# A change to a kernel

A Trainium2 kernel in Tile for eight cores. Each change is traced through the code before it is run; then its result is given, and at the end why.

## The inputs

From the reference program:

~~~python
kernel_name = 'mk_xattn_ffn_d1_seqx_r2_0ca223'
~~~

The reference program's inputs, by name, type and shape, before any split over the cores:

~~~text
x: bfloat16 [4, 1024, 1024]
ctx_1024: bfloat16 [4, 1024, 512]
L0_xattn_in_proj_w: bfloat16 [1024, 512]
L0_xattn_conv_w: bfloat16 [1024, 4]
L0_xattn_conv_b: bfloat16 [1024]
L0_xattn_x_proj_w: bfloat16 [64, 1024]
L0_xattn_dt_proj_w: bfloat16 [1024, 32]
L0_xattn_dt_proj_b: bfloat16 [1024]
L0_xattn_A_log: bfloat16 [1024, 16]
L0_xattn_D: bfloat16 [1024]
L0_ffn_W_base: bfloat16 [1024, 1024]
L0_ffn_b_base: bfloat16 [1024]
L0_ffn_W_router: bfloat16 [8, 1024]
L0_ffn_A_w: bfloat16 [8, 8, 1024]
L0_ffn_B_w: bfloat16 [8, 1024, 8]
~~~

## The kernel

This version passes the check below. Parts that the changes do not touch are left out, as marked.

~~~python
from contextlib import ExitStack
from concourse import mybir, bass
from concourse.libnrt import PhysicalAddress, get_dma_mask_from_physical, logical_to_physical_core_id
AF = mybir.ActivationFunctionType
ALU = mybir.AluOpType
ET = mybir.EngineType
bf = mybir.dt.bfloat16
f32 = mybir.dt.float32
CHUNKS = [512, 256, 256]
STARTS = [0, 512, 768]
L = 1024
P = 128
def input_shard_spec():
    b = ("core_a", "core_b")
    return {
        "x": (b, None, None),
        "ctx_1024": (b, None, None),
        "L0_xattn_in_proj_w": ("hbm", None),
        "L0_xattn_conv_w": ("hbm", None),
        "L0_xattn_conv_b": ("hbm",),
        "L0_xattn_x_proj_w": (None, "hbm"),
        "L0_xattn_dt_proj_w": ("hbm", None),
# ... lines 23 to 26 left out
def kernel(tc, ins, outs):
    with ExitStack() as ctx:
        _body(ctx, tc, ins, outs)
def _body(ctx, tc, ins, outs):
# ... lines 31 to 33 left out
    NCH = len(CHUNKS)
    TM = max(CHUNKS)
# ... lines 36 to 45 left out
    p2 = ctx.enter_context(tc.sbuf_pool(name="p2", bufs=2))
    psd = ctx.enter_context(tc.psum_pool(name="psd", bufs=2))
    psy = ctx.enter_context(tc.psum_pool(name="psy", bufs=2))
    psm = ctx.enter_context(tc.psum_pool(name="psm", bufs=2))
    def mm(out, lhsT, rhs, start, stop):
        nc.tensor.matmul(out, lhsT=lhsT, rhs=rhs, start=start, stop=stop, skip_group_check=True)
    wz = ph.tile([P, 512], bf, name="wz", tag="h")
    nc.vector.memset(wz[:], 0.0)
    wact = cst.tile([P, 2], f32, name="wact")
    nc.vector.memset(wact[:], 0.0)
    def pe_warm(n):
        wp = psm.tile([P, 512], f32, name="wp", tag="m")
        for _ in range(n):
            mm(wp[:], wz[:, 0:P], wz[:], True, True)
    def pe_dummy(n):
        wp = psm.tile([P, 512], f32, name="wd", tag="m")
        for _ in range(n):
            mm(wp[:, 0:256], wz[:, 0:P], wz[:, 0:256], True, True)
    def act_table(func):
        nc.scalar.activation(out=wact[:, 1:2], in_=wact[:, 0:1], func=func)
    ident = cst.tile([P, P], bf, name="ident")
# ... lines 67 to 69 left out
    ones = cst.tile([P, P], bf, name="ones")
    nc.vector.memset(ones[:], 1.0 / 1024.0)
    mhalf = cst.tile([P, 1], f32, name="mhalf")
    nc.vector.memset(mhalf[:], -0.5)
    al16 = cst.tile([P, 4, 16], bf, name="al16")
    nc.scalar.dma_start(out=al16[:], in_=ins["L0_xattn_A_log"][:, :].rearrange("(j p) n -> p j n", p=P))
    ipn = ph.tile([P, 4, 512], bf, name="ipn", tag="h")
    nc.sync.dma_start(out=ipn[:], in_=ins["L0_xattn_in_proj_w"][:, :].rearrange("(j p) d -> p j d", p=P))
    ctxT = pw.tile([P, 8, L], bf, name="ctxT", tag="wt")
    ctxn = [ph.tile([P, 4, 512], bf, name="ctxn0", tag="h"), ctxT[:, 4:6, :].rearrange("p a (b c) -> p (a b) c", c=512)]
    def ctx_load(g, n=1):
        nc.sync.dma_start(out=ctxn[g // 2][:, (g % 2) * 2:(g % 2) * 2 + 2 * n, :],
                          in_=ins["ctx_1024"][0, g * 256:(g + n) * 256, :].rearrange("(j p) d -> p j d", p=P))
    ctx_load(0)
    cw16 = cst.tile([P, 4, 4], bf, name="cw16")
    nc.sync.dma_start(out=cw16[:], in_=ins["L0_xattn_conv_w"][:, :].rearrange("(j p) k -> p j k", p=P))
    ctx_load(1)
    Bw = cst.tile([66, 1024], bf, name="Bw")
    dl = cst.tile([P, 4, L], bf, name="dl")
    cbd, half = dl[:, 2, 512:1024].rearrange("p (j e) -> p j e", e=P), dl[:, 3, 512:768]
    nc.vector.memset(half, 0.5)
    cb16 = cst.tile([P, 4], bf, name="cb16")
    nc.sync.dma_start(out=cb16[:], in_=ins["L0_xattn_conv_b"][:].rearrange("(j p) -> p j", p=P))
    xpn = p2.tile([64, 512], bf, name="xpn", tag="ot")
    nc.sync.dma_start(out=xpn[:], in_=ins["L0_xattn_x_proj_w"][:, :])
    dtn = cst.tile([P, 4, 32], bf, name="dtn")
    nc.sync.dma_start(out=dtn[:], in_=ins["L0_xattn_dt_proj_w"][:, :].rearrange("(j p) r -> p j r", p=P))
    db16 = cst.tile([P, 4], bf, name="db16")
    nc.sync.dma_start(out=db16[:], in_=ins["L0_xattn_dt_proj_b"][:].rearrange("(j p) -> p j", p=P))
    D16 = cst.tile([P, 4], bf, name="D16")
    nc.sync.dma_start(out=D16[:], in_=ins["L0_xattn_D"][:].rearrange("(j p) -> p j", p=P))
    sz = cst.tile([P, 4, L], bf, name="sz")
# ... lines 102 to 104 left out
    ZR = P * 2048
    ZMAP = [0, 0, 0, 0, 0, 1, 2, 3]
    zer = ctxT[:, 6:8, :].rearrange("p a b -> p (a b)")
    def z_clear():
        nc.gpsimd.memset(zer, 0.0)
    zreg = [nc.dram_tensor(f"zt{i}", [ZR + 2048], bf) for i in range(4)]
    zts = [zreg[k] for k in ZMAP]
    cds = nc.dram_tensor("cds", [16, L], bf)
    def zfill(i):
        nc.sync.dma_start(out=zreg[i][0:ZR].rearrange("(p f) -> p f", p=P), in_=zer)
    xnat = cst.tile([P, 4, 1024], bf, name="xnat")
    blk = 0
    blkof = {}
    for c in range(NCH):
        nb = CHUNKS[c] // 256
        for k in range(nb):
            blkof[(c, k)] = blk
            blk += 1
    def xnat_load(c, k):
        r0 = STARTS[c] + k * 128
        rows = bass.ds(hs * (CHUNKS[c] // 2) + r0, 128)
        b = blkof[(c, k)]
        nc.sync.dma_start(out=xnat[:, b, 0:512], in_=x[0, rows, bass.ds(hs * 512, 512)])
        nc.sync.dma_start(out=xnat[:, b, 512:1024], in_=x[0, rows, bass.ds(hn * 512, 512)])
    cbf = cst.tile([P, 4], f32, name="cbf")
    dbf = cst.tile([P, 4], f32, name="dbf")
    def casts():
        nc.vector.tensor_copy(out=cbf[:], in_=cb16[:])
        nc.vector.tensor_copy(out=dbf[:], in_=db16[:])
    Af = cst.tile([P, 4, 16], f32, name="Af")
    def a_prep():
        nc.scalar.activation(out=Af[:], in_=al16[:], func=AF.Exp)
        nc.vector.tensor_scalar(out=Af[:], in0=Af[:], scalar1=-1.0, scalar2=None, op0=ALU.mult)
    def evac(eng, out, in_):
        if eng == "A":
            nc.scalar.activation(out=out, in_=in_, func=AF.Copy)
        else:
            nc.vector.tensor_copy(out=out, in_=in_)
    nc.vector.tensor_scalar(out=cw16[:], in0=cw16[:], scalar1=0.5, scalar2=None, op0=ALU.mult)
    cdg = cst.tile([P, 16, P], bf, name="cdg")
# ... lines 145 to 148 left out
    Ddg = cst.tile([P, 4, P], bf, name="Ddg")
    nc.gpsimd.affine_select(out=Ddg[:], in_=D16[:].unsqueeze(2).to_broadcast([P, 4, P]),
                            pattern=[[0, 4], [1, P]], compare_op=ALU.is_equal, fill=0.0, base=0, channel_multiplier=-1)
    ipT = cst.tile([P, 4, 512], bf, name="ipT")
    def ip_tr():
        pts = [psm.tile([P, 512], bf, name="pti", tag="m") for _ in range(2)] + [psy.tile([P, 512], bf, name="pti", tag="y") for _ in range(2)]
        for dk in range(4):
            for j in range(4):
                nc.tensor.transpose(pts[dk][:, j * P:(j + 1) * P], ipn[:, j, dk * P:(dk + 1) * P], ident[:])
            evac("A" if dk % 2 else "D", ipT[:, dk, :], pts[dk][:])
    def ctx_tr(g, e0, e1, pool=psm, tag="m"):
        for d2 in range(2):
            pt = pool.tile([P, 2, 2, P], bf, name="pt2", tag=tag)
            for d in range(2):
                dk = d2 * 2 + d
                for j in range(2):
                    nc.tensor.transpose(pt[:, d, j, :], ctxn[g // 2][:, (g % 2) * 2 + j, dk * P:(dk + 1) * P], ident[:])
            evac(e1 if d2 else e0, ctxT[:, d2 * 2:d2 * 2 + 2, g * 256:(g + 1) * 256], pt[:].rearrange("p d j t -> p d (j t)"))
    xpT = cst.tile([P, 4, 64], bf, name="xpT")
    dtT = cst.tile([32, 512], bf, name="dtT")
    def small_tr():
        pt = psm.tile([P, 4, 64], bf, name="pt3", tag="m")
        for j in range(4):
            nc.tensor.transpose(pt[:, j, :], xpn[:, j * P:(j + 1) * P], ident[0:64, 0:64])
        evac("A", xpT[:], pt[:])
        pt = psm.tile([32, 512], bf, name="pt4", tag="m")
        for j in range(4):
            nc.tensor.transpose(pt[:, j * P:(j + 1) * P], dtn[:, j, :], ident[:])
        evac("A", dtT[:], pt[:])
    zst = cst.tile([P, 4, 2, 6], f32, name="zst")
    zmv = cst.tile([P, 4, 2], f32, name="zmv")
    zrs = cst.tile([P, 4], f32, name="zrs")
    znb = cst.tile([P, 4], f32, name="znb")
    def z_stats(js):
        for j in js:
            for k in range(2):
                nc.vector.bn_stats(out=zst[:, j, k, :], in_=sz[:, j, k * 512:(k + 1) * 512])
            nc.vector.bn_aggr(out=zmv[:, j, :], in_=zst[:, j, :, :])
    def z_fin():
        nc.vector.tensor_scalar(out=zrs[:], in0=zmv[:, :, 1], scalar1=1e-5, scalar2=None, op0=ALU.add)
        nc.gpsimd.tensor_tensor(out=zrs[:], in0=zrs[:], in1=mhalf[:, 0:1].to_broadcast([P, 4]), op=ALU.pow)
    def z_fin2():
        nc.vector.scalar_tensor_tensor(out=znb[:], in0=zmv[:, :, 0], scalar=-1.0, in1=zrs[:], op0=ALU.mult, op1=ALU.mult)
    def z_silu(js):
        for j in js:
            nc.scalar.activation(out=sz[:, j, :], in_=sz[:, j, :], func=AF.Silu, scale=zrs[:, j:j + 1], bias=znb[:, j:j + 1])
    xdr = cst.tile([64, L], bf, name="xdr")
    ya = [cst.tile([P, 4, CHUNKS[c] // 2], bf, name=f"ya{c}") for c in range(NCH)]
    gat = nc.dram_tensor("gat", [4, L, 1024], bf)
    WTH = {}
    def wt_alloc():
        WTH["w"] = WT = pw.tile([P, 8, 1098], bf, name="WT", tag="wt")
        nc.gpsimd.memset(WT[:, :, 1096:1097], -1.0 / 1024.0)
        nc.gpsimd.memset(WT[:, :, 1097:1098], 1.0 / 1024.0)
    CSb = cst.tile([P, 72], f32, name="CSb")
    nsend = 2 * sum(c // 256 for c in CHUNKS)
# ... lines 205 to 210 left out
    def dest(arm, peer):
        me = arm.logical % 8
        dphys = logical_to_physical_core_id(arm.logical - me + peer, arm.node_id_4 & 1, trn_type="TRN2")
        dpa = PhysicalAddress.from_phys(dphys)
        return dict(pid=dpa.pnc, routing_id=dpa.rid, dma_engine_mask=get_dma_mask_from_physical(arm.pa.phys, dphys))
    S = [dict() for _ in range(NCH)]
    u = cst.tile([P, 4, L], bf, name="u")
    xT = cst.tile([P, 8, 512], bf, name="xT")
    XI, XD, DU, DG = {}, {}, {}, {}
    def fe_alloc(g):
        XI[g] = xin = ph.tile([P, 4, 515], bf, name="xin", tag="h")
        if g == 0:
            nc.gpsimd.memset(xin[:, :, 0:3], 0.0)
        else:
            nc.gpsimd.tensor_copy(out=xin[:, :, 0:3], in_=halo[:])
    HL = cst.tile([P, 4, 16], bf, name="HL")
    HL0 = cst.tile([P, 16], bf, name="HL0")
    halo = cst.tile([P, 4, 3], bf, name="halo")
    def fe_in(g, o, N, ets, engs):
        c0 = g * 512
        for et in ets:
            pi = psm.tile([P, N], f32, name="pi", tag="m")
            for dk in range(4):
                mm(pi[:], ipT[:, dk, et * P:(et + 1) * P], ctxT[:, dk, c0 + o:c0 + o + N], dk == 0, dk == 3)
            evac(engs[et % 2], XI[g][:, et, 3 + o:3 + o + N], pi[:])
    IN = {}
    def fe_in0(hf, q, pool, tag, eng=None):
        o = hf * 256
        t = pool.tile([P, 2, 256], f32, name="pi0", tag=tag)
        for e in range(2):
            et = q * 2 + e
            for dk in range(4):
                mm(t[:, e, :], ipT[:, dk, et * P:(et + 1) * P], ctxT[:, dk, o:o + 256], dk == 0 and e == 0, False)
        IN[hf, q] = t
        if eng:
            fe_in0e(hf, q, eng)
    def fe_in0e(hf, q, eng):
        o = hf * 256
        evac(eng, XI[0][:, q * 2:q * 2 + 2, 3 + o:259 + o], IN[hf, q][:])
    TH = {}
    def fe_conv0(hf, q):
        o = hf * 256
        TH[hf, q] = t = psy.tile([P, 2, 256], f32, name="pv0", tag="y")
        for e in range(2):
            et = q * 2 + e
            mm(t[:, e, :], cbd[:, et, :], half, e == 0, False)
            for k in range(4):
                mm(t[:, e, :], cdg[:, et * 4 + k, :], XI[0][:, et, o + k:o + k + 256], False, False)
    def th_alloc():
        TH["t"] = pa.tile([P, 4, 2, 256], f32, name="th", tag="a")
    def fe_tanh0(hf, q):
        nc.scalar.activation(out=TH["t"][:, hf * 2 + q, :, :], in_=TH[hf, q][:], func=AF.Tanh)
    def fe_u0(hf, q):
        o = hf * 256
        nc.vector.scalar_tensor_tensor(out=u[:, q * 2:q * 2 + 2, o:o + 256], in0=TH["t"][:, hf * 2 + q, :, :], scalar=1.0,
                                       in1=TH[hf, q][:], op0=ALU.add, op1=ALU.mult)
    def fe_dt0(hf, pool, tag):
        o = hf * 256
        tiles = [pool.tile([P, 2, 256], f32, name="pd0", tag=tag) for _ in range(2)]
        for et in range(4):
            pd = tiles[et // 2][:, et % 2, :]
            mm(pd, dtT[:, et * P:(et + 1) * P], XD[0][0:32, o:o + 256], et % 2 == 0, False)
            mm(pd, dtT[:, et * P:(et + 1) * P], xdr[0:32, o:o + 256], False, False)
        for et in range(4):
            nc.scalar.activation(out=dl[:, et, o:o + 256], in_=tiles[et // 2][:, et % 2, :], func=AF.Softplus, bias=dbf[:, et:et + 1])
    def fe_halo():
        nc.gpsimd.tensor_copy(out=halo[:], in_=XI[0][:, :, 512:515])
    PV = {}
    def fe_conv_pe(g, ets):
        for et in ets:
            PV[et] = pv = psm.tile([P, 512], f32, name="pv", tag="m")
            for k in range(4):
                mm(pv[:], cdg[:, et * 4 + k, :], XI[g][:, et, k:k + 512], k == 0, k == 3)
    def fe_conv_act(g, ets):
        c0 = g * 512
        for et in ets:
            nc.scalar.activation(out=u[:, et, c0:c0 + 512], in_=PV[et][:], func=AF.Silu, scale=2.0, bias=cbf[:, et:et + 1])
    def fe_xd(g, o, N, eng, pool=psm, tag="m"):
        c0 = g * 512 + o
        px = pool.tile([64, N], f32, name="px", tag=tag)
        for et in range(4):
            mm(px[:], xpT[:, et, :], u[:, et, c0:c0 + N], et == 0, et == 3)
        if g not in XD:
            XD[g] = p2.tile([64, 512], bf, name="xd", tag="xd", bufs=1)
        evac(eng, XD[g][:, o:o + N], px[:])
    def fe_send(g, o, N, si):
        c0 = g * 512 + o
        for arm in tc.SwitchCoreId([ET.Pool], n=256):
            me = arm.logical % 8
            cc.remote_dma(xdr[:, c0:c0 + N], XD[g][:, o:o + N], remote_sem=sem_x[si], **dest(arm, me ^ 1))
    def fe_recv(g, o, N, si):
        c0 = g * 512 + o
        cc.wait_inc(sem_x[si], 16, acquire=[xdr[:, c0:c0 + N]])
    def fe_bsum(g, o=0, N=512):
        c0 = g * 512 + o
        nc.vector.tensor_tensor(out=xdr[32:64, c0:c0 + N], in0=XD[g][32:64, o:o + N], in1=xdr[32:64, c0:c0 + N], op=ALU.add)
    def fe_cst(g, o=0, N=512):
        c0 = g * 512 + o
        nc.sync.dma_start(out=cds[:, c0:c0 + N], in_=xdr[48:64, c0:c0 + N])
    def fe_c0(hf):
        o = hf * 256
        if hf == 0:
            S[0]["Cb"] = pc.tile([P, 16, 512], bf, name="Cb", tag="Cb0")
        for n in range(0, 16, 8):
            nc.sync.dma_start(out=S[0]["Cb"][:, n:n + 8, o:o + 256], in_=cds[n:n + 8, o:o + 256].unsqueeze(0).to_broadcast([P, 8, 256]))
    def fe_c(cs):
        for c in cs:
            T, cc0 = CHUNKS[c], STARTS[c]
            S[c]["Cb"] = Cb = pc.tile([P, 16, T], bf, name="Cb", tag=["Cb0", "Cb1", "Cb0"][c])
            q = 2048 // T
            for n in range(0, 16, q):
                nc.sync.dma_start(out=Cb[:, n:n + q, :], in_=cds[n:n + q, cc0:cc0 + T].unsqueeze(0).to_broadcast([P, q, T]))
    def fe_bdma(js):
        for j in js:
            dst = zts[j][0:P * 2049].rearrange("(p f) -> p f", f=2049)[:, 0:2048].rearrange("p (n t) -> n p t", t=P)[:, :, 0]
            nc.sync.dma_start(out=dst, in_=xdr[32:48, j * P:(j + 1) * P])
    def fe_bload(js):
        for j in js:
            DG[j] = dg = pc.tile([P, 2048], bf, name="dg", tag=f"dg{j % 6}")
            nc.sync.dma_start(out=dg[:], in_=zts[j][0:ZR].rearrange("(p f) -> p f", p=P))
    def fe_bt(hf):
        pb = psm.tile([P, 2, 64], f32, name="pb", tag="m")
        for j in range(2):
            o = (hf * 2 + j) * P
            mm(pb[:, j, :], XD[0][:, o:o + P], ident[0:64, 0:64], j == 0, False)
            mm(pb[:, j, :], xdr[:, o:o + P], ident[0:64, 0:64], False, True)
        XD["BT", hf] = BT = p2.tile([P, 2, 16], bf, name="BT", tag="BT")
        nc.vector.tensor_copy(out=BT[:], in_=pb[:, :, 32:48])
        for j in range(2):
            DG[hf * 2 + j] = pc.tile([P, 2048], bf, name="dg", tag=f"dg{hf * 2 + j}")
    def fe_bsel(hf, n, w):
        BT = XD["BT", hf]
        for j in range(2):
            nc.gpsimd.affine_select(out=DG[hf * 2 + j][:, n * P:(n + w) * P].rearrange("p (n t) -> p n t", t=P),
                                    in_=BT[:, j, n:n + w].unsqueeze(2).to_broadcast([P, w, P]),
                                    pattern=[[0, w], [1, P]], compare_op=ALU.is_equal, fill=0.0, base=0, channel_multiplier=-1)
    def fe_dt_pe(g, ets):
        c0 = g * 512
        for et in ets:
            PV[et] = pd = psm.tile([P, 512], f32, name="pd", tag="m")
            mm(pd[:], dtT[:, et * P:(et + 1) * P], XD[g][0:32, :], True, False)
            mm(pd[:], dtT[:, et * P:(et + 1) * P], xdr[0:32, c0:c0 + 512], False, True)
    def fe_dt_act(g, ets):
        c0 = g * 512
        for et in ets:
            nc.scalar.activation(out=dl[:, et, c0:c0 + 512], in_=PV[et][:], func=AF.Softplus, bias=dbf[:, et:et + 1])
    def fe_du(g, o, N, ets=range(4)):
        c0 = g * 512 + o
        if g not in DU:
            DU[g] = ph.tile([P, 4, 512], bf, name="du", tag="h")
        for et in ets:
            nc.vector.tensor_tensor(out=DU[g][:, et, o:o + N], in0=dl[:, et, c0:c0 + N], in1=u[:, et, c0:c0 + N], op=ALU.mult)
    def fe_xT(g, j0, eng, ets=range(4)):
        n = len(ets)
        pt = psm.tile([P, 2, n * P], bf, name="ptx", tag="m")
        for j in range(2):
            for k, et in enumerate(ets):
                nc.tensor.transpose(pt[:, j, k * P:(k + 1) * P], DU[g][:, et, (j0 + j) * P:(j0 + j + 1) * P], ident[:])
        evac(eng, xT[:, g * 4 + j0:g * 4 + j0 + 2, ets[0] * P:(ets[0] + n) * P], pt[:])
    def fe_ac(c):
        if c > 0:
            c0 = STARTS[c]
            S[c]["ac"] = ac = p2.tile([P, 4, 16], f32, name="ac", tag="ac")
            nc.vector.tensor_tensor(out=ac[:], in0=Af[:], in1=dl[:, :, c0:c0 + 1].to_broadcast([P, 4, 16]), op=ALU.mult)
            nc.scalar.activation(out=ac[:], in_=ac[:], func=AF.Exp)
    def sc_alloc(c):
        S[c]["yg"] = pw.tile([P, 2, 4, CHUNKS[c] // 2], bf, name="yg", tag=f"yg{c}")
    PIECES = []
# ... lines 379 to 384 left out
    NP = len(PIECES)
    AT, HT, HP, PY = {}, {}, {}, {}
    def p_clear(i):
        if i >= NP:
            return
        c, et, n0, nn, t0, T = PIECES[i]
        AT[i] = pa.tile([P, nn, T], f32, name="a", tag="a")
        nc.gpsimd.memset(AT[i][:, :, 0:1], 0.0)
    def p_exp(i, a=0, b=16):
        if i >= NP:
            return
        c, et, n0, nn, t0, T = PIECES[i]
        for n in range(a, min(b, nn)):
            nc.scalar.activation(out=AT[i][:, n, 1:T], in_=dl[:, et, t0 + 1:t0 + T], func=AF.Exp, scale=Af[:, et, n0 + n:n0 + n + 1])
    def hp_tile(t, et):
        if (t, et) not in HP:
            HP[(t, et)] = p2.tile([P, 16], bf, name="hp", tag="hp", bufs=6)
        return HP[(t, et)]
    def p_carry(i):
        c, et, n0, nn, t0, T = PIECES[i]
        t1 = t0 + T
        if t1 == L:
            return
        last = HT[i][:, :, T - 1:T]
        if t1 == 256:
            nc.vector.tensor_copy(out=HL0[:, n0:n0 + nn].unsqueeze(2), in_=last)
        elif i >= HL_FROM:
            hp = hp_tile(t1, et)
            nc.vector.tensor_tensor(out=hp[:, n0:n0 + nn].unsqueeze(2), in0=S[c + 1]["ac"][:, et, n0:n0 + nn].unsqueeze(2),
                                    in1=last, op=ALU.mult)
        else:
            nc.vector.tensor_copy(out=HL[:, et, n0:n0 + nn].unsqueeze(2), in_=last)
    def p_late0():
        ac = p2.tile([P, 16], f32, name="ac0", tag="ac0", bufs=1)
        nc.vector.tensor_tensor(out=ac[:], in0=Af[:, 0, :], in1=dl[:, 0, 256:257].to_broadcast([P, 16]), op=ALU.mult)
        nc.scalar.activation(out=ac[:], in_=ac[:], func=AF.Exp)
        return ac
    def p_late0b(ac):
        nc.vector.tensor_tensor(out=hp_tile(256, 0)[:], in0=ac[:], in1=HL0[:], op=ALU.mult)
    def p_late_carry():
        for et in range((HL_FROM + 3) // 4):
            n1 = min(16, (HL_FROM - et * 4) * 4)
            nc.vector.tensor_tensor(out=hp_tile(512, et)[:, 0:n1], in0=S[1]["ac"][:, et, 0:n1], in1=HL[:, et, 0:n1], op=ALU.mult)
    DB = {}
    def p_scan(i, hf):
        p_db(i, hf)
        p_ts(i, hf)
    def p_db(i, hf):
        c, et, n0, nn, t0, T = PIECES[i]
        nb, hn_, per = T // P, nn // 2, 512 // T
        if hf == 0:
            HT[i] = ph.tile([P, nn, T], bf, name="h", tag="h")
        DB[i, hf] = db = psd.tile([P, hn_, T], f32, name="db", tag="db")
        for b in range(2):
            nA = n0 + hf * hn_ + b * per
            for j in range(nb):
                mm(db[:, b * per:(b + 1) * per, j * P:(j + 1) * P], xT[:, t0 // P + j, et * P:(et + 1) * P],
                   DG[t0 // P + j][:, nA * P:(nA + per) * P], j == 0, False)
            if t0 > 0:
                mm(db[:, b * per:(b + 1) * per, 0:1], ident[:], HP[(t0, et)][:, nA:nA + per].unsqueeze(2), False, True)
    def p_ts(i, hf):
        c, et, n0, nn, t0, T = PIECES[i]
        hn_, db = nn // 2, DB[i, hf]
        nc.vector.tensor_tensor_scan(
            out=HT[i][:, hf * hn_:(hf + 1) * hn_, :].rearrange("p n t -> p (n t)"),
            data0=AT[i][:, hf * hn_:(hf + 1) * hn_, :].rearrange("p n t -> p (n t)"),
            data1=db[:].rearrange("p n t -> p (n t)"), initial=0.0, op0=ALU.mult, op1=ALU.add)
    def p_mul(i, hf=None):
        c, et, n0, nn, t0, T = PIECES[i]
        a, b = (0, nn) if hf is None else (hf * nn // 2, (hf + 1) * nn // 2)
        h = HT[i]
        eng = nc.gpsimd if hf is None else nc.vector
        eng.tensor_tensor(out=h[:, a:b, :], in0=h[:, a:b, :], in1=S[c]["Cb"][:, n0 + a:n0 + b, t0 - STARTS[c]:t0 - STARTS[c] + T], op=ALU.mult)
    def p_sum(i):
        if not 0 <= i < NP:
            return
        c, et, n0, nn, t0, T = PIECES[i]
        if n0 == 0:
            PY[(t0, et)] = py = psy.tile([P, T], f32, name="py", tag="y")
            mm(py[:], Ddg[:, et, :], u[:, et, t0:t0 + T], True, False)
        py = PY[(t0, et)]
        for n in range(nn):
            mm(py[:], ident[:], HT[i][:, n, :], False, n0 + n == 15)
    def gate_aps(i):
        c, et, n0, nn, t0, T = PIECES[i]
        h = CHUNKS[c] // 2
        a0, a1 = (t0 - STARTS[c]) // h, (t0 - STARTS[c] + T) // h
        return (S[c]["yg"][:, a0:a1, et, :], PY[(t0, et)][:].rearrange("p (a t) -> p a t", t=h),
                sz[:, et, t0:t0 + T].rearrange("p (a t) -> p a t", t=h))
    def p_gate(i):
        if not 0 <= i < NP:
            return
        c, et, n0, nn, t0, T = PIECES[i]
        if n0 + nn < 16:
            return
        yg, py, z = gate_aps(i)
        if c == 0 and et < 3:
            evac("A", yg, py)
        else:
            nc.vector.tensor_tensor(out=yg, in0=py, in1=z, op=ALU.mult)
    def p_gate_z(i):
        yg, py, z = gate_aps(i)
        nc.gpsimd.tensor_tensor(out=yg, in0=yg, in1=z, op=ALU.mult)
    def ysl(c, i, t0, t1):
        if i < 4:
            return S[c]["yg"][:, bass.ds(hp_, 1), i, t0:t1].rearrange("p a t -> p (a t)")
        return ya[c][:, i - 4, t0:t1]
    def y_send(c):
        yg = S[c]["yg"]
        for arm in tc.SwitchCoreId([ET.Pool], n=256):
            me = arm.logical % 8
            cc.remote_dma(ya[c][:], yg[:, 1 - me % 2, :, :], remote_sem=sem_y[c], **dest(arm, me ^ 1))
    WS = {}
    def w_load(jp):
        WS[jp] = wn = pw.tile([P, 2, 1024], bf, name="wn", tag="wn")
        r = bass.ds((hs if jp < 2 else hn) * 512 + (jp % 2) * 256, 256)
        for q, hv in ((0, hs), (1, hn)):
            nc.sync.dma_start(out=wn[:, :, q * 512:(q + 1) * 512],
                              in_=ins["L0_ffn_W_base"][r, bass.ds(hv * 512, 512)].rearrange("(j p) d -> p j d", p=P))
    def w_tr(jp, k2):
        WT = WTH["w"]
        wn = WS[jp]
        pt = psm.tile([P, 4, 256], bf, name="ptw", tag="m")
        for k in range(4):
            for j in range(2):
                nc.tensor.transpose(pt[:, k, j * P:(j + 1) * P], wn[:, j, (k2 * 4 + k) * P:(k2 * 4 + k + 1) * P], ident[:])
        evac("A", WT[:, k2 * 4:k2 * 4 + 4, jp * 256:(jp + 1) * 256], pt[:])
    def wr_load():
        stg = pw.tile([P, 2048], bf, name="stg", tag="wn")
        WS["ran"] = ran = stg[0:72, 0:1024]
        for q, hv in ((0, hs), (1, hn)):
            nc.sync.dma_start(out=ran[0:8, q * 512:(q + 1) * 512], in_=ins["L0_ffn_W_router"][:, bass.ds(hv * 512, 512)])
            nc.sync.dma_start(out=ran[8:72, q * 512:(q + 1) * 512],
                              in_=ins["L0_ffn_A_w"][:, :, bass.ds(hv * 512, 512)].rearrange("e r d -> (e r) d"))
        WS["bwn"] = bwn = stg[:, 1024:1536].rearrange("p (o e r) -> p o e r", o=8, e=8)
        for e in range(8):
            for q, hv in ((0, hs), (1, hn)):
                nc.sync.dma_start(out=bwn[:, q * 4:(q + 1) * 4, e, :],
                                  in_=ins["L0_ffn_B_w"][e, bass.ds(hv * 512, 512), :].rearrange("(j p) r -> p j r", p=P))
        for q, hv in ((0, hs), (1, hn)):
            nc.sync.dma_start(out=Bw[64:65, q * 512:(q + 1) * 512], in_=ins["L0_ffn_b_base"][bass.ds(hv * 512, 512)].unsqueeze(0))
    def wr_tr():
        WT = WTH["w"]
        ran, bwn = WS["ran"], WS["bwn"]
        pt = psm.tile([P, 8, 72], bf, name="ptr", tag="m")
        for k in range(8):
            nc.tensor.transpose(pt[:, k, :], ran[:, k * P:(k + 1) * P], ident[0:72, 0:72])
        evac("A", WT[:, :, 1024:1096], pt[:])
        pt = psm.tile([64, 8, P], bf, name="ptb", tag="m")
        for ob in range(8):
            nc.tensor.transpose(pt[:, ob, :], bwn[:, ob, :, :].rearrange("p e r -> p (e r)"), ident[:])
        nc.scalar.activation(out=Bw[0:64, :], in_=pt[:].rearrange("p a b -> p (a b)"), func=AF.Copy, scale=2.0)
    def w_cs(g):
        WT = WTH["w"]
        if g == 2:
            pcs = psm.tile([P, 72], f32, name="pcs2", tag="m")
            for k in range(8):
                mm(pcs[:], ones[:], WT[:, k, 1024:1096], k == 0, k == 7)
            nc.scalar.activation(out=CSb[:], in_=pcs[:], func=AF.Copy, scale=1024.0)
            return
        if g == 0:
            WS["cs"] = p2.tile([1, 1024], bf, name="cs", tag="ot")
        cs = WS["cs"]
        pcs = psm.tile([P, 512], f32, name="pcs", tag="m")
        for k in range(8):
            mm(pcs[:], ones[:], WT[:, k, g * 512:(g + 1) * 512], k == 0, k == 7)
        nc.scalar.activation(out=cs[:, g * 512:(g + 1) * 512], in_=pcs[0:1, :], func=AF.Copy, scale=1024.0)
        if g == 1:
            nc.sync.dma_start(out=Bw[65:66, :], in_=cs[:])
    F = {}
    def ffn_x2(c, k):
        b = blkof[(c, k)]
        f = F[(c, k)] = {}
        if k == 0:
            cc.wait_inc(sem_y[c], 16, acquire=[ya[c][:]])
        f["x2"] = x2 = p2.tile([P, 8, P], bf, name="x2", tag="x2", bufs=1)
        f["sq"] = sq = p2.tile([P, 8, P], bf, name="sq", tag="sq", bufs=1)
        for g in range(2):
            pp = psm.tile([P, 4, P], f32, name="pp", tag="m")
            for i in range(4):
                mm(pp[:, i, :], xnat[:, b, (g * 4 + i) * P:(g * 4 + i + 1) * P], ident[:], i == 0, False)
            for i in range(4):
                mm(pp[:, i, :], ident[:], ysl(c, g * 4 + i, k * P, (k + 1) * P), False, i == 3)
            evac("A", x2[:, g * 4:(g + 1) * 4, :], pp[:])
        nc.gpsimd.tensor_tensor(out=sq[:], in0=x2[:], in1=x2[:], op=ALU.mult)
    def ffn_pr(c, k):
        WT = WTH["w"]
        f = F[(c, k)]
        x2, sq = f["x2"], f["sq"]
        f["pr"] = pr = psm.tile([P, 75], f32, name="pr", tag="m")
        for i in range(8):
            mm(pr[:, 0:74], x2[:, i, :], WT[:, i, 1024:1098], i == 0, False)
        for i in range(8):
            mm(pr[:, 74:75], sq[:, i, :], ones[:, 0:1], False, i == 7)
    def ffn_a(c, k):
        f = F[(c, k)]
        f["ra"] = ra = p2.tile([P, 75], f32, name="ra", tag="ra", bufs=1)
        f["nm"] = nm = ra[:, 72:73]
        f["va"] = va = p2.tile([P, 2], f32, name="va", tag="va")
        f["rs"] = va[:, 1:2]
        f["lc"] = lc = p2.tile([P, 72], f32, name="lc", tag="lc", bufs=1)
        f["m8"] = m8 = p2.tile([P, 8], f32, name="m8", tag="m8")
        f["gw"] = gw = p2.tile([P, 8], f32, name="gw", tag="gw")
        return [
# ... lines 589 to 593 left out
            lambda: nc.vector.tensor_scalar(out=gw[:], in0=lc[:, 0:8], scalar1=m8[:, 0:1], scalar2=None, op0=ALU.subtract)]
    def ffn_rs(c, k):
        f = F[(c, k)]
        nc.gpsimd.tensor_tensor(out=f["rs"], in0=f["va"][:, 0:1], in1=mhalf[:], op=ALU.pow)
    def ffn_exp(c, k):
        f = F[(c, k)]
        nc.scalar.activation(out=f["gw"][:], in_=f["gw"][:], func=AF.Exp, scale=f["rs"])
    def ffn_g(c, k, g):
        WT = WTH["w"]
        f = F[(c, k)]
        if g == 0:
            f["t1"] = p2.tile([P, 1024], bf, name="t1", tag="t1", bufs=1)
        po = psm.tile([P, 512], f32, name="po", tag="m")
        for i in range(8):
            mm(po[:], f["x2"][:, i, :], WT[:, i, g * 512:(g + 1) * 512], i == 0, i == 7)
        nc.scalar.activation(out=f["t1"][:, g * 512:(g + 1) * 512], in_=po[:], func=AF.Copy, scale=f["rs"])
    def ffn_b(c, k):
        f = F[(c, k)]
        gw, m8, lc, rs, nm = f["gw"], f["m8"], f["lc"], f["rs"], f["nm"]
        gs = p2.tile([P, 1], f32, name="gs", tag="gs")
        f["hg"] = hg = p2.tile([P, 66], bf, name="hg", tag="hg", bufs=1)
# ... lines 615 to 622 left out
    def ffn_aug(c, k):
        f = F[(c, k)]
        pg = psm.tile([66, P], bf, name="pg", tag="m")
        nc.tensor.transpose(pg[:], f["hg"][:], ident[:])
        f["aug"] = aug = p2.tile([66, P], bf, name="aug", tag="aug")
        evac("A", aug[:], pg[:])
    def ffn_out(c, k, eng, halves=(0, 1)):
        f = F[(c, k)]
        b = blkof[(c, k)]
        if 0 in halves:
            f["ot"] = p2.tile([P, 1024], bf, name="ot", tag="ot")
        ot = f["ot"]
        for g in halves:
            po = psm.tile([P, 512], f32, name="po2", tag="m")
            mm(po[:], ident[:], xnat[:, b, g * 512:(g + 1) * 512], True, False)
            for i in range(4):
                mm(po[:, i * P:(i + 1) * P], ysl(c, g * 4 + i, k * P, (k + 1) * P), ident[:], False, False)
            if eng == "A":
                mm(po[:], ident[:], f["t1"][:, g * 512:(g + 1) * 512], False, False)
            mm(po[:], f["aug"][:], Bw[:, g * 512:(g + 1) * 512], False, True)
            if eng == "A":
                evac("A", ot[:, g * 512:(g + 1) * 512], po[:])
            else:
                nc.vector.tensor_tensor(out=ot[:, g * 512:(g + 1) * 512], in0=po[:], in1=f["t1"][:, g * 512:(g + 1) * 512], op=ALU.add)
    def ffn_tail(c, k):
        WT = WTH["w"]
# ... lines 649 to 651 left out
        f["x2"] = x2 = p2.tile([P, 8, P], bf, name="x2", tag="x2", bufs=1)
        f["sq"] = sq = p2.tile([P, 8, P], bf, name="sq", tag="sq", bufs=1)
        por = [psd.tile([P, 512], f32, name="por", tag="db") for _ in range(2)]
        pog = [psm.tile([P, 512], f32, name="pog0", tag="m"), psy.tile([P, 512], f32, name="pog1", tag="y")]
        pp = [psm.tile([P, 4, P], f32, name="pp", tag="m") for _ in range(2)]
        def pp_y(g):
            for i in range(4):
                mm(pp[g][:, i, :], ident[:], ysl(c, g * 4 + i, k * P, (k + 1) * P), False, i == 3)
        def por_y(g):
            for i in range(4):
                mm(por[g][:, i * P:(i + 1) * P], ysl(c, g * 4 + i, k * P, (k + 1) * P), ident[:], False, False)
        for g in range(2):
            for i in range(4):
                mm(pp[g][:, i, :], xnat[:, b, (g * 4 + i) * P:(g * 4 + i + 1) * P], ident[:], i == 0, False)
            if g == 0:
                pp_y(0)
        for g in range(2):
            mm(por[g][:], ident[:], xnat[:, b, g * 512:(g + 1) * 512], True, False)
        por_y(0)
        evac("A", x2[:, 0:4, :], pp[0][:])
        nc.vector.tensor_tensor(out=sq[:, 0:4, :], in0=x2[:, 0:4, :], in1=x2[:, 0:4, :], op=ALU.mult)
        for i in range(4):
            mm(pog[0][:], x2[:, i, :], WT[:, i, 0:512], i == 0, False)
        pp_y(1)
        evac("A", x2[:, 4:8, :], pp[1][:])
        nc.vector.tensor_tensor(out=sq[:, 4:8, :], in0=x2[:, 4:8, :], in1=x2[:, 4:8, :], op=ALU.mult)
        por_y(1)
        ffn_pr(c, k)
        for j, op in enumerate(ffn_a(c, k)):
            op()
            if j == 3:
                ffn_rs(c, k)
        for i in range(4, 8):
            mm(pog[0][:], x2[:, i, :], WT[:, i, 0:512], False, i == 7)
        for i in range(8):
            mm(pog[1][:], x2[:, i, :], WT[:, i, 512:1024], i == 0, i == 7)
        ffn_exp(c, k)
        for op in ffn_b(c, k):
            op()
        t1 = p2.tile([P, 1024], bf, name="t1", tag="t1", bufs=1)
        f["ot"] = ot = p2.tile([P, 1024], bf, name="ot", tag="ot")
        ffn_aug(c, k)
        for g in range(2):
            mm(por[g][:], f["aug"][:], Bw[:, g * 512:(g + 1) * 512], False, True)
        for g in range(2):
            nc.scalar.activation(out=t1[:, g * 512:(g + 1) * 512], in_=pog[g][:], func=AF.Copy, scale=f["rs"])
            nc.vector.tensor_tensor(out=ot[:, g * 512:(g + 1) * 512], in0=por[g][:], in1=t1[:, g * 512:(g + 1) * 512], op=ALU.add)
            o_send(c, k, [g], 3 + g)
    def o_send(c, k, halves=(0, 1), si=None):
        Tt = CHUNKS[c] // 2
        for arm in tc.SwitchCoreId([ET.Pool], n=256):
            me = arm.logical % 8
            bb, hh = me // 2, me % 2
            r0 = STARTS[c] + hh * Tt + k * P
            for q in halves:
                col = (q ^ hh) * 512
                cc.remote_dma(gat[bb, r0:r0 + P, col:col + 512], F[(c, k)]["ot"][:, q * 512:(q + 1) * 512],
                              remote_sem=sem_o[blkof[(c, k)] if si is None else si], **dest(arm, 0))
    def store(c, k):
        Tt, c0 = CHUNKS[c] // 2, STARTS[c]
        with tc.If(pid2 == 0):
            ge = gat[:, c0:c0 + 2 * Tt, :].rearrange("b (h t) d -> b h t d", h=2)[:, :, k * P:(k + 1) * P, :]
            oe = out[:, c0:c0 + 2 * Tt, :].rearrange("b (h t) d -> b h t d", h=2)[:, :, k * P:(k + 1) * P, :]
            cc.wait_inc(sem_o[blkof[(c, k)]], 2 * (4 * 16 + 4 * 8), acquire=[gat[:, c0 + h * Tt + k * P:c0 + h * Tt + (k + 1) * P, :] for h in range(2)])
            for h in range(2):
                nc.sync.dma_start(out=oe[:, h], in_=ge[:, h])
    def store_half(c, g, si):
        Tt, c0 = CHUNKS[c] // 2, STARTS[c]
        with tc.If(pid2 == 0):
            r = [(slice(c0 + h * Tt, c0 + (h + 1) * Tt), slice((g ^ h) * 512, (g ^ h) * 512 + 512)) for h in range(2)]
            cc.wait_inc(sem_o[si], 4 * 16 + 4 * 8, acquire=[gat[:, a, b] for a, b in r])
            for a, b in r:
                nc.sync.dma_start(out=out[:, a, b], in_=gat[:, a, b])
    LAG = 3
    hooks, mid = {}, {}
    def at(i, *fs):
        hooks.setdefault(i, []).extend(fs)
    def after(i, hf, *fs):
        mid.setdefault((i, hf), []).extend(fs)
    def ffn_steps(s0, c, k):
        A, B = {}, {}
        def run(D, mk, *js):
            def go():
                if not D:
                    D["l"] = mk(c, k)
                for j in js:
                    D["l"][j]()
            return go
        at(s0, lambda: ffn_x2(c, k))
        at(s0 + 1, lambda: ffn_pr(c, k))
        after(s0 + 2, 0, run(A, ffn_a, 0, 1, 3), lambda: ffn_rs(c, k))
        after(s0 + 2, 1, run(A, ffn_a, 2))
        after(s0 + 3, 0, run(A, ffn_a, 4))
        after(s0 + 3, 1, run(A, ffn_a, 5))
        at(s0 + 3, lambda: ffn_g(c, k, 0), lambda: ffn_exp(c, k))
        after(s0 + 4, 0, run(B, ffn_b, 0, 1))
        after(s0 + 4, 1, run(B, ffn_b, 2, 3))
        at(s0 + 4, lambda: ffn_g(c, k, 1))
        after(s0 + 5, 0, run(B, ffn_b, 4))
        after(s0 + 5, 1, run(B, ffn_b, 5))
        at(s0 + 5, lambda: ffn_aug(c, k))
        at(s0 + 6, lambda: ffn_out(c, k, "A"))
        at(s0 + 7, lambda: o_send(c, k))
    HL_FROM = 15
    EXP_SKIP = {7, 12}
    at(2, lambda: p_mul(1))
    at(3, lambda: ctx_tr(2, "A", "A"), lambda: ctx_tr(3, "A", "A"))
    after(3, 0, lambda: z_stats([2]))
    after(3, 1, lambda: z_stats([3]), lambda: z_fin())
    after(4, 0, lambda: z_fin2())
    at(4, lambda: fe_alloc(1), lambda: fe_in(1, 0, 512, [0, 1], "AA"), *[lambda j=j: zfill(j) for j in range(4)])
    at(5, lambda: fe_in(1, 0, 512, [2, 3], "AA"), lambda: xnat_load(0, 0))
    at(6, lambda: fe_conv_pe(1, [0, 1]), lambda: wt_alloc(), lambda: wr_load())
    at(7, lambda: fe_conv_act(1, [0, 1]), lambda: z_silu([0, 1, 2, 3]))
    at(8, lambda: fe_conv_pe(1, [2, 3]), lambda: fe_conv_act(1, [2, 3]), lambda: xnat_load(0, 1))
    at(9, lambda: fe_xd(1, 0, 512, "A"), lambda: fe_send(1, 0, 512, 2), lambda: p_gate_z(1), lambda: p_gate_z(3), lambda: wr_tr(), lambda: w_load(0))
    at(10, lambda: w_tr(0, 0), lambda: w_tr(0, 1), lambda: w_load(1), lambda: fe_recv(1, 0, 512, 2), lambda: fe_bsum(1), lambda: fe_bdma([4, 5, 6, 7]), lambda: fe_cst(1))
    at(11, lambda: w_cs(2), lambda: fe_dt_pe(1, [0, 1]), lambda: fe_bload([4, 5]), lambda: fe_c([1]), lambda: p_gate_z(7))
    at(12, lambda: fe_dt_act(1, [0, 1]))
    at(13, lambda: fe_dt_pe(1, [2, 3]), lambda: fe_dt_act(1, [2, 3]), lambda: w_tr(1, 0), lambda: w_tr(1, 1), lambda: w_load(2))
    at(14, lambda: fe_ac(1), lambda: fe_ac(2), lambda: fe_du(1, 0, 512))
    at(15, lambda: p_late_carry(), lambda: fe_xT(1, 0, "A"), lambda: fe_xT(1, 2, "A"), lambda: sc_alloc(1), lambda: p_gate_z(11))
    at(16, lambda: w_tr(2, 0), lambda: w_tr(2, 1), lambda: w_load(3))
    at(17, lambda: w_tr(3, 0), lambda: w_tr(3, 1))
    at(18, lambda: y_send(0), lambda: fe_bload([6, 7]), lambda: fe_c([2]))
    at(19, lambda: xnat_load(1, 0), lambda: xnat_load(2, 0))
    at(20, lambda: w_cs(0))
    at(21, lambda: w_cs(1))
    at(23, lambda: sc_alloc(2))
    at(26, lambda: y_send(1))
    ffn_steps(19, 0, 0)
    ffn_steps(23, 0, 1)
    ffn_steps(27, 1, 0)
    at(28, lambda: store(0, 0))
    at(31, lambda: store(0, 1))
    with tc.manual_schedule(engines={ET.Activation, ET.Pool, ET.DVE, ET.PE, ET.SP}):
        act_table(AF.Exp)
        z_clear()
        pe_warm(8)
        a_prep()
        ip_tr()
        casts()
        ctx_tr(0, "D", "A")
        ctx_tr(1, "D", "A", psy, "y")
        fe_alloc(0)
        pe_dummy(4)
        fe_in0(0, 0, psd, "db", "D")
        fe_in0(0, 1, psd, "db", "A")
        z_stats([0])
        th_alloc()
        fe_conv0(0, 0)
        fe_conv0(0, 1)
        fe_tanh0(0, 0)
        fe_u0(0, 0)
        fe_tanh0(0, 1)
        small_tr()
        fe_in0(1, 0, psm, "m")
        fe_u0(0, 1)
        act_table(AF.Softplus)
        fe_xd(0, 0, 256, "D", psy, "y")
        fe_send(0, 0, 256, 0)
        fe_in0e(1, 0, "D")
        fe_in0(1, 1, psm, "m", "D")
        z_stats([1])
        for i in range(3):
            p_clear(i)
        fe_recv(0, 0, 256, 0)
        fe_dt0(0, psy, "y")
        fe_bt(0)
        fe_bsel(0, 0, 4)
        fe_bsel(0, 4, 4)
        fe_bsel(0, 8, 8)
        fe_bsum(0, 0, 256)
        fe_cst(0, 0, 256)
        fe_c0(0)
        fe_du(0, 0, 256)
        fe_conv0(1, 0)
        fe_xT(0, 0, "D")
        sc_alloc(0)
        p_exp(0, 0, 4)
        fe_tanh0(1, 0)
# ... lines 833 to 840 left out
        fe_u0(1, 1)
        fe_xd(0, 256, 256, "A")
        fe_send(0, 256, 256, 1)
        fe_halo()
        p_exp(1, 4)
        act_table(AF.Softplus)
        p_ts(0, 1)
        p_carry(0)
        p_scan(1, 0)
        fe_recv(0, 256, 256, 1)
        fe_dt0(1, psy, "y")
        fe_bt(1)
        p_clear(3)
        p_clear(4)
        fe_bsel(1, 0, 4)
        fe_bsel(1, 4, 4)
        fe_bsel(1, 8, 8)
        p_mul(0)
        fe_bsum(0, 256, 256)
        fe_cst(0, 256, 256)
        fe_c0(1)
        p_db(1, 1)
        fe_du(0, 256, 256, [0])
        fe_xT(0, 2, "A", [0])
        p_ts(1, 1)
        p_carry(1)
        fe_du(0, 256, 256, [1, 2, 3])
        p_late0b(p_late0())
        p_exp(2)
        fe_xT(0, 2, "A", [1, 2, 3])
        p_exp(3)
        p_exp(4)
        for i in range(2, NP + LAG):
            if i < NP:
                p_clear(i + 3)
                p_scan(i, 0)
                for f in mid.get((i, 0), []):
                    f()
            if 2 < i < NP:
                p_carry(i - 1)
                p_mul(i - 1)
            if i == NP - 1:
                p_mul(i, 0)
            p_sum(i - LAG)
            if i < NP:
# ... lines 886 to 888 left out
            if i == NP - 1:
                p_mul(i, 1)
            p_gate(i - LAG)
            for hk in hooks.get(i, []):
                hk()
            if i not in EXP_SKIP:
                if i - 1 in EXP_SKIP:
                    p_exp(i + 2)
# ... lines 897 to 903 left out
~~~

## The check

Each version is built for the chip and then run in the instruction-level simulator with its race detector on. The run must end, and the outputs must be finite and agree with the reference within bounds. A version can fail by a data race, a semaphore race, a deadlock, NaN or inf, wrong values, a read of memory that it has not written, or a refusal by the build. The simulator fills memory that was never written with NaN and refuses most reads of bytes that still belong to an earlier tile. Tile gives a tile its slot at its first write; tiles of one tag take their slots in the order in which the code first writes them, while other ready work may be reordered; a deadlock over slots is found when the kernel is built.

## Change 1, to the kernel above

~~~diff
--- before.py
+++ after.py
@@ -167,14 +167,15 @@
     xpT = cst.tile([P, 4, 64], bf, name="xpT")
     dtT = cst.tile([32, 512], bf, name="dtT")
     def small_tr():
-        pt = psm.tile([P, 4, 64], bf, name="pt3", tag="m")
+        both = psd.tile([P, 2, 1024], bf, name="pts", tag="db")
+        pt = both[:, 0, 0:256].rearrange("p (j k) -> p j k", k=64)
         for j in range(4):
             nc.tensor.transpose(pt[:, j, :], xpn[:, j * P:(j + 1) * P], ident[0:64, 0:64])
-        evac("A", xpT[:], pt[:])
-        pt = psm.tile([32, 512], bf, name="pt4", tag="m")
+        evac("A", xpT[:], pt)
+        pt = both[0:32, 1, 0:512]
         for j in range(4):
             nc.tensor.transpose(pt[:, j * P:(j + 1) * P], dtn[:, j, :], ident[:])
-        evac("A", dtT[:], pt[:])
+        evac("A", dtT[:], pt)
     zst = cst.tile([P, 4, 2, 6], f32, name="zst")
     zmv = cst.tile([P, 4, 2], f32, name="zmv")
     zrs = cst.tile([P, 4], f32, name="zrs")
@@ -236,7 +237,9 @@
     IN = {}
     def fe_in0(hf, q, pool, tag, eng=None):
         o = hf * 256
-        t = pool.tile([P, 2, 256], f32, name="pi0", tag=tag)
+        if hf == 0 and q == 0:
+            IN["t"] = pool.tile([P, 2, 2, 256], f32, name="pi0", tag=tag)
+        t = IN["t"][:, q, :, :] if hf == 0 else pool.tile([P, 2, 256], f32, name="pi0", tag=tag)[:]
         for e in range(2):
             et = q * 2 + e
             for dk in range(4):
@@ -246,7 +249,7 @@
             fe_in0e(hf, q, eng)
     def fe_in0e(hf, q, eng):
         o = hf * 256
-        evac(eng, XI[0][:, q * 2:q * 2 + 2, 3 + o:259 + o], IN[hf, q][:])
+        evac(eng, XI[0][:, q * 2:q * 2 + 2, 3 + o:259 + o], IN[hf, q])
     TH = {}
     def fe_conv0(hf, q):
         o = hf * 256
@@ -524,12 +527,13 @@
         for q, hv in ((0, hs), (1, hn)):
             nc.sync.dma_start(out=Bw[64:65, q * 512:(q + 1) * 512], in_=ins["L0_ffn_b_base"][bass.ds(hv * 512, 512)].unsqueeze(0))
     def wr_tr():
-        WT = WTH["w"]
-        ran, bwn = WS["ran"], WS["bwn"]
+        WT, ran = WTH["w"], WS["ran"]
         pt = psm.tile([P, 8, 72], bf, name="ptr", tag="m")
         for k in range(8):
             nc.tensor.transpose(pt[:, k, :], ran[:, k * P:(k + 1) * P], ident[0:72, 0:72])
         evac("A", WT[:, :, 1024:1096], pt[:])
+    def wb_tr():
+        bwn = WS["bwn"]
         pt = psm.tile([64, 8, P], bf, name="ptb", tag="m")
         for ob in range(8):
             nc.tensor.transpose(pt[:, ob, :], bwn[:, ob, :, :].rearrange("p e r -> p (e r)"), ident[:])
@@ -728,7 +732,7 @@
         hooks.setdefault(i, []).extend(fs)
     def after(i, hf, *fs):
         mid.setdefault((i, hf), []).extend(fs)
-    def ffn_steps(s0, c, k):
+    def ffn_steps(s0, c, k, fast=False):
         A, B = {}, {}
         def run(D, mk, *js):
             def go():
@@ -739,22 +743,33 @@
             return go
         at(s0, lambda: ffn_x2(c, k))
         at(s0 + 1, lambda: ffn_pr(c, k))
-        after(s0 + 2, 0, run(A, ffn_a, 0, 1, 3), lambda: ffn_rs(c, k))
-        after(s0 + 2, 1, run(A, ffn_a, 2))
-        after(s0 + 3, 0, run(A, ffn_a, 4))
-        after(s0 + 3, 1, run(A, ffn_a, 5))
-        at(s0 + 3, lambda: ffn_g(c, k, 0), lambda: ffn_exp(c, k))
-        after(s0 + 4, 0, run(B, ffn_b, 0, 1))
-        after(s0 + 4, 1, run(B, ffn_b, 2, 3))
-        at(s0 + 4, lambda: ffn_g(c, k, 1))
-        after(s0 + 5, 0, run(B, ffn_b, 4))
-        after(s0 + 5, 1, run(B, ffn_b, 5))
-        at(s0 + 5, lambda: ffn_aug(c, k))
-        at(s0 + 6, lambda: ffn_out(c, k, "A"))
-        at(s0 + 7, lambda: o_send(c, k))
+        if not fast:
+            after(s0 + 2, 0, run(A, ffn_a, 0, 1, 3))
+            after(s0 + 2, 1, run(A, ffn_a, 2), lambda: ffn_rs(c, k))
+            after(s0 + 3, 0, run(A, ffn_a, 4))
+            after(s0 + 3, 1, run(A, ffn_a, 5))
+            at(s0 + 3, lambda: ffn_g(c, k, 0), lambda: ffn_exp(c, k))
+            after(s0 + 4, 0, run(B, ffn_b, 0, 1))
+            after(s0 + 4, 1, run(B, ffn_b, 2, 3))
+            at(s0 + 4, lambda: ffn_g(c, k, 1))
+            after(s0 + 5, 0, run(B, ffn_b, 4, 5))
+            at(s0 + 5, lambda: ffn_aug(c, k))
+            at(s0 + 6, lambda: ffn_out(c, k, "A"))
+            at(s0 + 7, lambda: o_send(c, k))
+        else:
+            after(s0 + 2, 0, run(A, ffn_a, 0, 1, 3))
+            after(s0 + 2, 1, run(A, ffn_a, 2, 4, 5), lambda: ffn_rs(c, k))
+            at(s0 + 2, lambda: ffn_g(c, k, 0), lambda: ffn_exp(c, k))
+            after(s0 + 3, 0, run(B, ffn_b, 0, 1, 2, 3))
+            after(s0 + 3, 1, run(B, ffn_b, 4, 5))
+            at(s0 + 3, lambda: ffn_g(c, k, 1))
+            after(s0 + 4, 0, lambda: ffn_aug(c, k))
+            at(s0 + 4, lambda: ffn_out(c, k, "A"))
+            at(s0 + 5, lambda: o_send(c, k))
     HL_FROM = 15
     EXP_SKIP = {7, 12}
-    at(2, lambda: p_mul(1))
+    after(2, 0, lambda: fe_du(0, 256, 256, [1, 2, 3]))
+    at(2, lambda: p_mul(1), lambda: fe_xT(0, 2, "A", [1, 2, 3]))
     at(3, lambda: ctx_tr(2, "A", "A"), lambda: ctx_tr(3, "A", "A"))
     after(3, 0, lambda: z_stats([2]))
     after(3, 1, lambda: z_stats([3]), lambda: z_fin())
@@ -764,24 +779,27 @@
     at(6, lambda: fe_conv_pe(1, [0, 1]), lambda: wt_alloc(), lambda: wr_load())
     at(7, lambda: fe_conv_act(1, [0, 1]), lambda: z_silu([0, 1, 2, 3]))
     at(8, lambda: fe_conv_pe(1, [2, 3]), lambda: fe_conv_act(1, [2, 3]), lambda: xnat_load(0, 1))
-    at(9, lambda: fe_xd(1, 0, 512, "A"), lambda: fe_send(1, 0, 512, 2), lambda: p_gate_z(1), lambda: p_gate_z(3), lambda: wr_tr(), lambda: w_load(0))
-    at(10, lambda: w_tr(0, 0), lambda: w_tr(0, 1), lambda: w_load(1), lambda: fe_recv(1, 0, 512, 2), lambda: fe_bsum(1), lambda: fe_bdma([4, 5, 6, 7]), lambda: fe_cst(1))
-    at(11, lambda: w_cs(2), lambda: fe_dt_pe(1, [0, 1]), lambda: fe_bload([4, 5]), lambda: fe_c([1]), lambda: p_gate_z(7))
+    at(9, lambda: fe_xd(1, 0, 512, "A"), lambda: fe_send(1, 0, 512, 2), lambda: p_gate_z(1), lambda: p_gate_z(3), lambda: wr_tr())
+    at(10, lambda: wb_tr(), lambda: w_load(0), lambda: fe_recv(1, 0, 512, 2), lambda: fe_bsum(1), lambda: fe_bdma([4, 5, 6, 7]), lambda: fe_cst(1))
+    at(11, lambda: fe_dt_pe(1, [0, 1]), lambda: fe_bload([4, 5]), lambda: fe_c([1]), lambda: p_gate_z(7))
     at(12, lambda: fe_dt_act(1, [0, 1]))
-    at(13, lambda: fe_dt_pe(1, [2, 3]), lambda: fe_dt_act(1, [2, 3]), lambda: w_tr(1, 0), lambda: w_tr(1, 1), lambda: w_load(2))
-    at(14, lambda: fe_ac(1), lambda: fe_ac(2), lambda: fe_du(1, 0, 512))
-    at(15, lambda: p_late_carry(), lambda: fe_xT(1, 0, "A"), lambda: fe_xT(1, 2, "A"), lambda: sc_alloc(1), lambda: p_gate_z(11))
-    at(16, lambda: w_tr(2, 0), lambda: w_tr(2, 1), lambda: w_load(3))
-    at(17, lambda: w_tr(3, 0), lambda: w_tr(3, 1))
+    at(13, lambda: fe_dt_pe(1, [2, 3]), lambda: fe_dt_act(1, [2, 3]))
+    after(14, 0, lambda: fe_du(1, 0, 512))
+    at(14, lambda: fe_xT(1, 0, "A"), lambda: fe_xT(1, 2, "A"), lambda: fe_ac(1), lambda: fe_ac(2))
+    after(15, 0, lambda: p_late_carry())
+    at(15, lambda: w_tr(0, 0), lambda: w_tr(0, 1), lambda: w_load(1), lambda: sc_alloc(1), lambda: p_gate_z(11))
+    at(16, lambda: w_tr(1, 0), lambda: w_tr(1, 1), lambda: w_load(2))
+    at(17, lambda: w_tr(2, 0), lambda: w_tr(2, 1), lambda: w_load(3))
     at(18, lambda: y_send(0), lambda: fe_bload([6, 7]), lambda: fe_c([2]))
-    at(19, lambda: xnat_load(1, 0), lambda: xnat_load(2, 0))
+    at(18, lambda: w_cs(2))
+    at(19, lambda: w_tr(3, 0), lambda: w_tr(3, 1), lambda: xnat_load(1, 0), lambda: xnat_load(2, 0))
     at(20, lambda: w_cs(0))
     at(21, lambda: w_cs(1))
     at(23, lambda: sc_alloc(2))
     at(26, lambda: y_send(1))
     ffn_steps(19, 0, 0)
     ffn_steps(23, 0, 1)
-    ffn_steps(27, 1, 0)
+    ffn_steps(27, 1, 0, True)
     at(28, lambda: store(0, 0))
     at(31, lambda: store(0, 1))
     with tc.manual_schedule(engines={ET.Activation, ET.Pool, ET.DVE, ET.PE, ET.SP}):
@@ -794,7 +812,7 @@
         ctx_tr(0, "D", "A")
         ctx_tr(1, "D", "A", psy, "y")
         fe_alloc(0)
-        pe_dummy(4)
+        small_tr()
         fe_in0(0, 0, psd, "db", "D")
         fe_in0(0, 1, psd, "db", "A")
         z_stats([0])
@@ -804,7 +822,6 @@
         fe_tanh0(0, 0)
         fe_u0(0, 0)
         fe_tanh0(0, 1)
-        small_tr()
         fe_in0(1, 0, psm, "m")
         fe_u0(0, 1)
         act_table(AF.Softplus)
@@ -861,13 +878,13 @@
         fe_c0(1)
         p_db(1, 1)
         fe_du(0, 256, 256, [0])
+        act_table(AF.Exp)
         fe_xT(0, 2, "A", [0])
+        ac0 = p_late0()
         p_ts(1, 1)
         p_carry(1)
-        fe_du(0, 256, 256, [1, 2, 3])
-        p_late0b(p_late0())
+        p_late0b(ac0)
         p_exp(2)
-        fe_xT(0, 2, "A", [1, 2, 3])
         p_exp(3)
         p_exp(4)
         for i in range(2, NP + LAG):
~~~

### Trace

1. Diff, in order.
 - `small_tr`: one psd tile `pts` [P,2,1024] bf, tag `db`, instead of two psm tiles.
 - `fe_in0`, `fe_in0e`: for `hf == 0`, one psd tile [P,2,2,256] f32 sliced by `q`; `IN` now holds APs.
 - `wr_tr` split into `wr_tr` and `wb_tr`.
 - `ffn_steps`: `ffn_rs` after item 2; a `fast` form for (1, 0).
 - Hooks 2 to 19: `fe_du`, `fe_xT`, `fe_ac`, `p_late_carry`, `w_tr`, `w_load`, `w_cs(2)` moved.
 - Prologue: `pe_dummy(4)` removed, `small_tr` earlier, `act_table(AF.Exp)` added, `p_late0` split from `p_late0b`.

2. Do the wider psd tiles fit? `pts` is 2 x 1024 x 2 = 4096 bytes, two banks. `pi0` is 2 x 2 x 256 x 4 = 4096 bytes, two banks. `db` has `per = 512 // T` over two `b`, so 1024 f32, also 4096 bytes. With two slots psd takes 4 banks, psy 2, psm 2: eight, as before.

3. Do the two groups in `pi0` clear each other's bits? `q` picks a 2 KiB half, so each `q` has its own bank. Start is `dk == 0 and e == 0`, once per bank. The Trainium skill's PSUM page states that a `first_mm` clears the bank holding the output only, so q=1 leaves q=0 intact; e=1 finds clear bits and overwrites, then adds. Closed.

4. `small_tr`: `both[:, 0, 0:256]` viewed as j, k=64 lies in bank 0; `both[0:32, 1, 0:512]` starts at byte 2048, in bank 1. Each transpose has unit step and even counts of 2-byte elements. The ACT copies read exactly the written parts. `xpn`, `dtn` and `ident` are written earlier in the code. `pts` is released by the second copy, before a third `db` tile is wanted. `IN[hf, q]` is an AP on both branches, so dropping `[:]` is consistent.

5. Stage buffers: does `stg` lose its slot before `wb_tr` reads `bwn`? At 9 `wr_tr` reads `ran`; at 10 `wb_tr` stands before `w_load(0)`. Then each load follows the transposes of the block before it: 15 `w_tr(0)`, `w_load(1)`; 16 `w_tr(1)`, `w_load(2)`; 17 `w_tr(2)`, `w_load(3)`; 19 `w_tr(3)`. Even with a single slot no load precedes its release. Readers: `w_cs(0)` at 20 needs columns 0:512 (done at 16), `w_cs(1)` at 21 needs 512:1024 (done at 19), and `CSb` is written at 18, before `ffn_a` starts at 21.

6. psm slots around hook 11: `fe_dt_pe(1, [0, 1])` holds both until `fe_dt_act` at 12. The new hooks 11 and 12 ask for no other psm tile in between. No cycle.

7. Fast `ffn_steps(27, 1, 0, True)`: `t1` has one buffer, and `ffn_g(1,0,0)` at 29 takes it while `ffn_out(0,1)` at 29 reads the old one. The steps for s0=23 are registered first, so that read comes first. `x2` at 27 likewise follows `ffn_g(0,1,1)`. `lc` and `ra` are taken at 29, after `ffn_b(0,1)` ends at 28; `hg` at 30, after `ffn_aug` at 28. `ffn_a` and `ffn_b` are partly left out; the printed item 5 reads `lc` and `m8`, not `rs`, and `ffn_tail` already issues item 2 before `ffn_rs`. The bodies of items 0 to 4 are not judged.

8. Piece count, from the carry constants: `db` implies nn=4 for T=512 and nn=8 for T=256. Chunk 0 then has et0 as pieces 0 to 3 (two at t0=0, two at t0=256), and et1 to et3 as four pieces each: 0 to 15. `y_send(0)` at 18 = 15 + LAG and `y_send(1)` at 26 = 23 + LAG agree. The list itself is left out; this count follows from its users. The fast callbacks end at 31, inside the 32 pieces so obtained.

9. Late `fe_du(0, 256, 256, [1, 2, 3])` and `fe_xT`: pieces 2 and 3 read only et0 of blocks 2 and 3, written in the prologue. Piece 4, et1, first needs the others, at i=4; they are written at i=2. `DU[0]` lives until hook 2: `HT[2]` is taken just before. Tag `h` must already hold four `HT` tiles plus `xin` at i=5 to 8, while here `HT[0..2]` plus `du` make four. Closed.

10. Hook 14: `fe_du(1, 0, 512)` in `after(14, 0)` follows `fe_dt_act(1, [2, 3])` of 13; `fe_xT` follows it, and `fe_ac(1)` writes `S[1]["ac"]` at the end of 14. In the prologue, `p_late0()` reads `Af` and `dl[:, 0, 256:257]`, both present, and `p_late0b(ac0)` still stands after `p_carry(1)` has filled `HL0`.

11. `p_late_carry`, now `after(15, 0, ...)`: is all of `HL` written by then? With `HL_FROM = 15`, et runs over `range(4)`; for et=0 to 2, n1=16; for et=3, n1 = (15 - 12) * 4 = 12, so it reads `HL[:, 3, 0:12]`. Those columns come from pieces 12 (0:4), 13 (4:8) and 14 (8:12), by `nc.vector.tensor_copy(out=HL[:, et, n0:n0 + nn]...)`.

12. Loop order at i=15: `p_scan(15, 0)`, then `for f in mid.get((i, 0), [])`, then `if 2 < i < NP: p_carry(i - 1)`. So `p_carry(14)` comes after the callback. At i=13 and i=14 the calls are `p_carry(12)` and `p_carry(13)`. The old place, `at(15, ...)`, ran in the hooks after `p_carry(14)`. The new read of `HL[:, 3, 8:12]` precedes its only printed writer, and `HL` has no printed memset. Both are DVE instructions under the manual schedule; Tile's dependence runs from the earlier read to the later write, so it does not bring the write forward.

13. Consequence: `hp_tile(512, 3)[:, 8:12]` is `ac` times never-written bytes, filled with NaN. Piece 23 (c=1, et=3, n0=8, t0=512) injects `HP[(512, 3)][:, nA:nA + per]` into column 0 of `db`; the scan then carries NaN through `HT[23]`, and `p_sum` into y. `p_carry(15)` writes only 12:16, so nothing covers it. `HL` is a tile of its own, so no earlier tile's bytes are refused here.

14. Forecast: banks, slots and the other moved reads close. The moved `p_late_carry` reads four carry columns before they exist, on every schedule; the unwritten bytes should show as NaN, in that multiply and on into the output.

Verdict before the run: it produces NaN or inf (chance of passing: 4 in 100).

### Result

The version read memory that it had not written, or went out of bounds.

~~~text
concourse.bass_interp.WorkerFailure: Worker process crashed during simulation: 1 (exit code 1), 2 (exit code 1), 3 (exit code 1), 4 (exit code 1), 5 (exit code 1), 6 (exit code 1), 7 (exit code 1), 8 (exit code 1)
Worker 1 raised RuntimeError: Attempt to read data for sbuf tensor HL_196 (id: 44) accessed memory that's partially uninitialized
(The other workers' errors are in this exception's `raised`, and on stderr.)
~~~

## Trying a fix

Steps 11 to 13 found this fault. Worker 1's message names `HL_196` (id 44) as partially uninitialized, which is the early read of `HL[:, 3, 8:12]` by the callback in `after(15, 0, ...)`. A repair must place `p_late_carry` after `p_carry(14)` and before piece 16; the hooks of 15, printed after that carry, do so.

~~~diff
--- before.py
+++ after.py
@@ -787,6 +787,5 @@
     after(14, 0, lambda: fe_du(1, 0, 512))
     at(14, lambda: fe_xT(1, 0, "A"), lambda: fe_xT(1, 2, "A"), lambda: fe_ac(1), lambda: fe_ac(2))
-    after(15, 0, lambda: p_late_carry())
-    at(15, lambda: w_tr(0, 0), lambda: w_tr(0, 1), lambda: w_load(1), lambda: sc_alloc(1), lambda: p_gate_z(11))
+    at(15, lambda: p_late_carry(), lambda: w_tr(0, 0), lambda: w_tr(0, 1), lambda: w_load(1), lambda: sc_alloc(1), lambda: p_gate_z(11))
     at(16, lambda: w_tr(1, 0), lambda: w_tr(1, 1), lambda: w_load(2))
     at(17, lambda: w_tr(2, 0), lambda: w_tr(2, 1), lambda: w_load(3))
~~~

At i=15 the hooks follow `p_carry(14)`, so all 60 carry columns that are read exist; `p_scan(16, 0)` still finds its `hp` tile. No tile is added and the six `hp` slots are filled in the same order. The build already passed with the other moves. What remains is hidden behind piece 15: the fast steps, where `ffn_a` items 4 and 5 now precede `ffn_rs` and item 4 is left out, and the later weight hooks. Chance of passing: 88 in 100.

The patched version passed the check.

The run confirms that, with the read put behind `p_carry(14)`, no further fault shows in the simulator; the patched version was not run on a chip. The patch cures the order. It gives up one part of the change, the early place of `p_late_carry`, which stands again at the head of the hooks of 15, and keeps the rest. The try's sentence that a repair "must place `p_late_carry` after `p_carry(14)`" is too strict. With `HL_FROM = 14` the early callback would read only `HL[:, 3, 0:8]`, and `p_carry(14)` would write its four columns straight into `hp_tile(512, 3)` from `S[1]["ac"]`, which `fe_ac(1)` has written in the hooks of 14. By the printed code that also removes the early read and keeps the early place; it was not run.

## Why change 1 failed

The rule comes from the check's text: a version can fail by a read of memory that it has not written. Pieces 12 and 13 have written eight of the twelve columns that the callback reads for et = 3, which is why only part was missing.

The first kernel was protected by the loop's order alone, since `at(15, ...)` runs after the carries. A chip would be harmed: the multiply would take whatever SBUF held in the other four columns. Not run.

The trace in hindsight. The cause was right, the predicted symptom was not: steps 11 and 12 found the lines, but the run stopped at the read itself.

Step 14, "should show as NaN, in that multiply and on into the output", is false: the simulator refused the read, so no NaN reached the output. Step 13's path through piece 23 recounts correctly but was not reached.

Step 8, "The fast callbacks end at 31", is too wide: it holds for the `after` callbacks and not for `at(s0 + 5, ...)`, which with s0 = 27 is 32. That hook still runs, because hooks run to 34.

Step 9 rested on the unprinted buffer count of `ph`, step 8 on the left-out piece list. The patched version keeps the rest of the change and passes, so the simulator found no fault in what steps 2 to 7, 9 and 10 closed.

To carry over. When a read of a tile is moved earlier, check that the last writer of every byte it reads, here `p_carry(i - 1)` in the same iteration, still stands before the new place. A first read by a DVE instruction, such as this multiply's read of `HL`, of bytes without an earlier write is refused at the read.
